# A change to a kernel

A Trainium2 kernel in raw Bass. Each change is traced through the code before it is run; then its result is given, and at the end why.

## The inputs

From the reference program:

~~~python
kernel_name = 'mk_perceiver_d4_seqx_r4_52ba4f'
~~~

The reference program's inputs, by name, type and shape:

~~~text
x: float32 [16, 64, 256]
ctx_1024: float32 [16, 1601, 256]
mask_BxSxS2_bk1: bool [16, 64, 1601]
mask_1xSxS2_ff0: float32 [1, 64, 1601]
L0_attn_wq: float32 [256, 64]
L0_attn_bq: float32 [64]
L0_attn_wqc: float32 [64, 128]
L0_attn_bqc: float32 [128]
L0_attn_wqr: float32 [256, 128]
L0_attn_bqr: float32 [128]
L0_attn_wkv: float32 [256, 64]
L0_attn_bkv: float32 [64]
L0_attn_wkr: float32 [256, 128]
L0_attn_bkr: float32 [128]
L0_attn_wkc: float32 [64, 128]
L0_attn_bkc: float32 [128]
L0_attn_wv: float32 [64, 256]
L0_attn_bv: float32 [256]
L0_attn_wo: float32 [256, 256]
L0_attn_bo: float32 [256]
L0_ffn_Wg: float32 [8, 256]
L0_ffn_W1: float32 [8, 682, 256]
L0_ffn_W2: float32 [8, 682, 256]
L0_ffn_W3: float32 [8, 256, 682]
L1_xattn_Wq: float32 [256, 512]
L1_xattn_Wk: float32 [256, 512]
L1_xattn_Wv: float32 [256, 512]
L1_xattn_Wo: float32 [512, 256]
L1_xattn_bo: float32 [256]
L1_attn_w_qkv: float32 [768, 256]
L1_attn_b_qkv: float32 [768]
L1_attn_w_out: float32 [256, 256]
L1_attn_b_out: float32 [256]
L1_ffn_w1: float32 [1024, 256]
L1_ffn_conv_w: float32 [1024, 1, 3]
L1_ffn_conv_b: float32 [1024]
L1_ffn_w2: float32 [256, 1024]
L2_xattn_kernel_q: float32 [1, 1, 256, 256]
L2_xattn_kernel_k: float32 [1, 1, 256, 256]
L2_xattn_kernel_v: float32 [1, 1, 256, 256]
L2_xattn_bias_q: float32 [256]
L2_xattn_bias_k: float32 [256]
L2_xattn_bias_v: float32 [256]
L2_attn_Wq: float32 [256, 256]
L2_attn_Wk: float32 [256, 256]
L2_attn_Wv: float32 [256, 256]
L2_attn_Wfc: float32 [256, 256]
L2_attn_bfc: float32 [256]
L2_attn_gamma: float32 [256]
L2_attn_beta: float32 [256]
L2_ffn_wg_red: float32 [16, 256]
L2_ffn_wg: float32 [8, 16]
L2_ffn_w1: float32 [8, 256, 1024]
L2_ffn_b1: float32 [8, 1024]
L2_ffn_w2: float32 [8, 1024, 256]
L2_ffn_b2: float32 [8, 256]
L3_attn_cpe1_w: float32 [256, 1, 3]
L3_attn_cpe1_b: float32 [256]
L3_attn_norm1_g: float32 [256]
L3_attn_norm1_b: float32 [256]
L3_attn_in_w: float32 [256, 256]
L3_attn_in_b: float32 [256]
L3_attn_actp_w: float32 [256, 256]
L3_attn_actp_b: float32 [256]
L3_attn_dwc_w: float32 [256, 1, 3]
L3_attn_dwc_b: float32 [256]
L3_attn_qk_w: float32 [256, 512]
L3_attn_qk_b: float32 [512]
L3_attn_lepe_w: float32 [256, 1, 3]
L3_attn_lepe_b: float32 [256]
L3_attn_out_w: float32 [256, 256]
L3_attn_out_b: float32 [256]
L3_attn_cpe2_w: float32 [256, 1, 3]
L3_attn_cpe2_b: float32 [256]
L3_attn_norm2_g: float32 [256]
L3_attn_norm2_b: float32 [256]
L3_attn_fc1_w: float32 [256, 1024]
L3_attn_fc1_b: float32 [1024]
L3_attn_fc2_w: float32 [1024, 256]
L3_attn_fc2_b: float32 [256]
L3_ffn_router_w: float32 [8, 256]
L3_ffn_w1: float32 [8, 256, 1024]
L3_ffn_w2: float32 [8, 1024, 256]
~~~

## The kernel

This version passes the check below. Parts that the changes do not touch are left out, as marked.

~~~python
from contextlib import ExitStack
import numpy as np
import concourse.bass as bass
from concourse import mybir
F32 = mybir.dt.float32
U32 = mybir.dt.uint32
U8 = mybir.dt.uint8
BF16 = mybir.dt.bfloat16
ALU = mybir.AluOpType
ACT = mybir.ActivationFunctionType
AX = mybir.AxisListType
P = 128
B, S, D = 16, 64, 256
M = 1601
TOK = B * S
NT = TOK // P
DC = D // P
# ... lines 18 to 20 left out
BANK = 512
# ... lines 22 to 24 left out
E8 = 8
PAIRS = H16 // 2
PAIR_F = 2 * HD
NEG = -1.0e30
# ... lines 29 to 34 stand in the diff
    ("L0_bq", 1), ("L0_bkv", 1), ("L0_bqc", 1), ("L0_bkc", 1), ("L0_bqr", 1), ("L0_bkr", 1),
    ("L0_bqr_sw", 1), ("L0_bkr_sw", 1), ("L1a_bqk", 4), ("L1f_cw", 24), ("L1f_cb", 8),
# ... lines 37 to 47 left out
class Signal:
    def __init__(self, nc, ctx, name, credit=0):
        self.sem = ctx.enter_context(nc.semaphore(name))
        self.credit = credit
    def at(self, count):
        return count + self.credit
class Kit:
    pass
def give_credits(nc, signals):
    with nc.Block() as block:
        @block.sync
        def _(sp):
            for s in signals:
                if s.credit:
                    sp.sem_inc(s.sem, s.credit)
class Job:
    def __init__(self, groups, by, drain):
        self.groups, self.by, self.drain = groups, by, drain
def matmul_pass(nc, k, jobs, loaded=()):
# ... lines 67 to 69 left out
    for job in jobs:
        if job.by == "act":
            na += 1
            nth.append((k.act_drained, base_a + na))
        else:
            nv += 1
            nth.append((k.dve_drained, base_v + nv))
    with nc.Block() as block:
        @block.tensor
        def _(pe):
            for sem, value in loaded:
                pe.wait_ge(sem, value)
            for j, job in enumerate(jobs):
# ... lines 83 to 93 left out
                last.then_inc(k.filled, 1)
        @block.scalar
        def _(act):
            for j, job in enumerate(jobs):
                if job.by == "act":
                    act.wait_ge(k.filled, base_f + j + 1)
                    job.drain(act, k.ps[:, j % 8, :]).then_inc(k.act_drained, 1)
        @block.vector
        def _(dve):
            for j, job in enumerate(jobs):
                if job.by == "dve":
                    dve.wait_ge(k.filled, base_f + j + 1)
                    job.drain(dve, k.ps[:, j % 8, :]).then_inc(k.dve_drained, 1)
# ... lines 107 to 114 left out
        def _(sp):
            for dst, src in copies:
                sp.dma_start(dst, src).then_inc(k.weights, 16)
# ... lines 118 to 140 left out
        def _(act):
            act.wait_ge(k.ln_step, base + 2 * NT + 1)
            act.activation(k.rstd[:, 1, :], k.rstd[:, 0, :], ACT.Sqrt).then_inc(k.ln_root, 1)
# ... lines 144 to 160 left out
def add_transposed(nc, k, srcT, dst, add=True):
    jobs = []
    for t in range(NT):
        groups = [(lambda bank, c=c: bank[:, c * P:(c + 1) * P], [(srcT[:, c, t * P:(t + 1) * P], None)])
                  for c in range(DC)]
# ... lines 166 to 172 left out
def linear_jobs(wt, xT, kchunks, width, drain, by="act", krows=P):
# ... lines 174 to 182 left out
def residual_linear(nc, k, xT, w, kchunks, bias_row, dst, loaded=(), add=True):
    jobs = []
    for t in range(NT):
        products = [(xT[:, c, t * P:(t + 1) * P], w[:, c, :]) for c in range(kchunks)]
# ... lines 187 to 195 left out
def softmax_cross_attention(nc, k, name, ins, heads16, q_all):
    TPB = PAIRS if heads16 else 4
    U = 2 * TPB
    with ExitStack() as ctx:
        def sb(n, shape, dt=F32):
            return ctx.enter_context(nc.sbuf_tensor(f"{name}_{n}", shape, dt))
        def signal(n, credit=0):
            return Signal(nc, ctx, f"{name}_{n}", credit)
        rows_sb = sb("rows", [P, 2, KT, D])
# ... lines 205 to 218 left out
        loaded = [signal(f"loaded{j}") for j in range(2)]
# ... lines 220 to 225 left out
        t_filled = signal("t_filled", 8)
# ... lines 227 to 233 left out
        S_BANK, T_BANK, O_BANK = 0, 4, 6
        n_loads = 5 if heads16 else 3
# ... lines 236 to 431 left out
        def sb(n, shape, dt=F32):
            return ctx.enter_context(nc.sbuf_tensor(f"{name}_{n}", shape, dt))
        def signal(n, credit=0):
            return Signal(nc, ctx, f"{name}_{n}", credit)
        RPB = (KT + 1) // 2
        NR = 2 * RPB
        rows_sb = sb("rows", [P, 2, KT, D])
# ... lines 439 to 442 left out
        loaded = [signal(f"loaded{j}") for j in range(2)]
# ... lines 444 to 447 left out
        o_taken = signal("o_taken", 2)
# ... lines 449 to 508 left out
            def _(act):
                with act.Fori(0, B // 2) as i:
                    for r in range(NR):
                        act.wait_ge(s_filled.sem, i * (4 * NR) + 4 * (r + 1))
                        act.wait_ge(av_done.sem, i * NR + av_done.at(r - 1))
                        for x, t in enumerate(tiles_of(r)):
                            rows = key_rows(t)
                            act.activation(w_sb[0:rows, r % 2, x, :, :].rearrange("p g (r n) -> p r g n", n=P),
                                           k.ps[0:rows, 0:4, x * D:(x + 1) * D].rearrange(
                                               "p r (g n) -> p r g n", n=P), ACT.Silu).then_inc(s_taken.sem, 1)
# ... lines 519 to 533 left out
        last = dve.scalar_tensor_tensor(out[:, g * 8:(g + 1) * 8, :],
                                        xT[:, g:g + 1, bass.ds(at, S)].broadcast_to((P, 8, S)), scale,
                                        k.blocks8[:].unsqueeze(2).broadcast_to((P, 8, S)), ALU.mult, ALU.mult)
# ... lines 537 to 547 left out
        def sb(n, shape, dt=F32):
            return ctx.enter_context(nc.sbuf_tensor(f"{name}_{n}", shape, dt))
        def signal(n, credit=0):
            return Signal(nc, ctx, f"{name}_{n}", credit)
# ... lines 552 to 558 left out
        loaded = [signal(f"loaded{j}") for j in range(2)]
# ... lines 560 to 575 left out
            def _(sp):
                with sp.Fori(0, B // 2) as i:
                    for j in range(2):
                        sp.wait_ge(av_done.sem, i * 2 + av_done.at(j - 1))
                        sp.dma_start(ctxT[:, j, :, :], ins["ctxT"][i * 2 + j].rearrange("c p n -> p c n")
                                     ).then_inc(loaded[j].sem, 16)
            @block.gpsimd
            def _(pool):
                with pool.Fori(0, B // 2) as i:
                    for j in range(2):
                        pool.wait_ge(av_done.sem, i * 2 + av_done.at(j - 1))
                        pool.tensor_copy(q_sb[:, j, :, :], qT[:, :, bass.ds(i * P + j * S, S)]
                                         ).then_inc(q_ready.sem, 1)
# ... lines 589 to 680 left out
def self_attention(nc, k, name, qT, kT, v_all, attT, softmax, eps=0.0):
    with ExitStack() as ctx:
        def sb(n, shape, dt=F32):
            return ctx.enter_context(nc.sbuf_tensor(f"{name}_{n}", shape, dt))
        def signal(n, credit=0):
            return Signal(nc, ctx, f"{name}_{n}", credit)
# ... lines 687 to 702 left out
        t_filled = signal("t_filled")
# ... lines 704 to 706 left out
        done = signal("done", 1)
        step = signal("step")
        give_credits(nc, [wT_ready, av_done, taken, done])
        with nc.Block() as block:
            @block.gpsimd
            def _(pool):
                with pool.Fori(0, B // 2) as i:
                    for j in range(2):
                        pool.wait_ge(av_done.sem, i * 2 + av_done.at(j - 1))
                        pool.tensor_copy(kb[:, j, :, :], kT[:, :, bass.ds(i * P + j * S, S)]).then_inc(ready.sem, 1)
                        pool.tensor_copy(vb[:, j, :], v_all[:, i * 2 + j, :]).then_inc(ready.sem, 1)
# ... lines 718 to 765 left out
            def _(dve):
                with dve.Fori(0, B // 2) as i:
                    per_body = 8
                    count = [0]
                    def link(ins_):
                        count[0] += 1
                        ins_.then_inc(step.sem, 1)
                        dve.wait_ge(step.sem, i * per_body + count[0])
# ... lines 774 to 779 left out
                    if softmax:
# ... lines 781 to 789 left out
                        for j in range(2):
# ... lines 791 to 793 left out
                            dve.tensor_tensor(w[:, j, :, :], w[:, j, :, :], mxs[:, j, :].unsqueeze(2).broadcast_to(
                                (P, PAIRS, S)), ALU.mult).then_inc(w_ready.sem, 1)
# ... lines 796 to 806 left out
                    for j in range(2):
                        out = attT[:, :, bass.ds(i * P + j * S, S)]
                        dve.wait_ge(av_done.sem, i * 2 + av_done.at(j + 1))
                        dve.wait_ge(done.sem, i * 2 + done.at(j))
# ... lines 811 to 824 left out
                        if softmax:
                            dve.tensor_reduce(out, summed, AX.X, ALU.add).then_inc(done.sem, 1)
                        else:
                            dve.tensor_scalar(den[:], den[:], eps, None, ALU.add)
                            link(dve.tensor_reduce(num[:], summed, AX.X, ALU.add))
# ... lines 830 to 966 stand in the diff
        def _(dve):
            def link(ins_):
                k.n_dve_link += 1
                ins_.then_inc(k.dve_link, 1)
                dve.wait_ge(k.dve_link, k.n_dve_link)
            steps(dve, link)
def scalar_block(nc, k, steps):
    with nc.Block() as block:
        @block.scalar
        def _(act):
            def link(ins_):
                k.n_act_link += 1
                ins_.then_inc(k.act_link, 1)
                act.wait_ge(k.act_link, k.n_act_link)
            steps(act, link)
# ... lines 982 to 994 stand in the diff
            link(dve.max_index(idx[:, t, :], top[:, t, :], logits[:, t, :]))
        link(dve.tensor_copy(idxf[:], idx[:]))
        for r in range(2):
            link(dve.tensor_tensor(hot[:, :, r, :], k.iota8[:].unsqueeze(1).broadcast_to((P, NT, E8)),
                                   idxf[:, :, r:r + 1].broadcast_to((P, NT, E8)), ALU.is_equal))
# ... lines 1000 to 1016 stand in the diff
    matmul_pass(nc, k, [Job(groups, "dve", lambda e, bank: e.tensor_copy(
        logits[:].rearrange("p t e -> p (t e)"), bank[:, 0:NT * E8]))], [loaded])
def conv3(dve, link, out, src, w, bias, batches=B):
# ... lines 1020 to 1024 left out
class Stage:
    def __init__(self, nc, name):
        self.nc, self.name, self.ctx = nc, name, ExitStack()
# ... lines 1028 to 1032 left out
    def sb(self, n, shape, dt=F32):
        return self.ctx.enter_context(self.nc.sbuf_tensor(f"{self.name}_{n}", shape, dt))
# ... lines 1035 to 1040 left out
def stage_L0_attn(nc, k, ins):
    normed(nc, k)
    with Stage(nc, "L0a") as st:
# ... lines 1044 to 1052 left out
        loaded = load_block(nc, k, copies)
# ... lines 1054 to 1059 left out
        for n, bias in (("q", "L0_bq"), ("kv", "L0_bkv")):
            jobs += linear_jobs(w["w" + n], k.xnT, DC, 64, add_bias(k.col(bias), ACT.Gelu)(cT[n]))
        for n in "qk":
            for x, (suffix, table) in enumerate((("", k.rope_cos), ("_sw", k.rope_sin))):
                def drain(e, bank, m, n_, n=n, x=x, suffix=suffix, table=table):
# ... lines 1065 to 1068 left out
                jobs += linear_jobs(w[f"w{n}r{suffix}"], k.xnT, DC, 128, drain, by="dve")
# ... lines 1070 to 1077 left out
        for pair in range(B // 2):
            groups = [(lambda bank, h=h: bank[0:S, h * D:(h + 1) * D],
# ... lines 1080 to 1090 left out
def stage_L0_ffn(nc, k, ins):
    normed(nc, k)
    with Stage(nc, "L0f") as st:
# ... lines 1094 to 1103 stand in the diff
        INNER, HDIM = 512, 64
        IC = INNER // P
        q_ctx = st.sb("q_ctx", [P, B, 2, BANK])
        with Stage(nc, "L1q") as s2:
# ... lines 1108 to 1113 left out
            for h in range(8):
                r = HDIM * (h % 2)
                for f in range(DC):
                    for n in range(NHALF):
                        products = [(wkT[r:r + HDIM, h // 2, f * P:(f + 1) * P],
# ... lines 1119 to 1127 left out
        loaded = load_block(nc, k, [(wv[:], wk(ins["L1x_Wv"])), (wo[:], wk(ins["L1x_Wo"]))])
        accT = st.sb("accT", [P, DC, 8, TOK])
        oT = st.sb("oT", [P, IC, TOK])
        rows = q_ctx[:].rearrange("p b f n -> p b (f n)")
        jobs = []
        for b in range(B):
            for f in range(DC):
                groups = [(lambda bank, t=t: bank[:, t * P:(t + 1) * P],
# ... lines 1136 to 1156 left out
        loaded = load_block(nc, k, [(wqkv[:], wk(ins["L1a_wqkv"])), (wo[:], wk(ins["L1a_wo"]))])
# ... lines 1158 to 1161 left out
        bias = k.col("L1a_bqk")
# ... lines 1163 to 1186 left out
    def steps(dve, link):
        link(dve.tensor_reduce(amax[:], src[:], AX.X, ALU.max, apply_absolute_value=True))
        link(dve.tensor_scalar(amax[:], amax[:], 1e-5, None, ALU.max))
        link(dve.reciprocal(inv[:], amax[:]))
        link(dve.tensor_scalar(sc[:], inv[:], 127.0, None, ALU.mult))
        link(dve.reciprocal(inv[:], sc[:]))
        link(dve.tensor_tensor(src[:], src[:], sc[:].unsqueeze(2).broadcast_to((P, NT, width)), ALU.mult))
        round_clip(dve, link, src[:], -128.0, 127.0)
        link(dve.tensor_tensor(src[:], src[:], inv[:].unsqueeze(2).broadcast_to((P, NT, width)), ALU.mult))
    vector_block(nc, k, steps)
def quantise_weight(nc, k, st, name, w, chunks, width):
    part, mean, sc = (st.sb(name + n, [P, 1]) for n in ("part", "mean", "scale"))
# ... lines 1199 to 1203 left out
    def steps(dve, link):
        link(dve.reciprocal(sc[:], mean[:]))
        link(dve.tensor_scalar(w[:], w[:], sc[:, 0:1], None, ALU.mult))
        round_clip(dve, link, w[:], -1.0, 1.0)
    vector_block(nc, k, steps)
    return mean
def stage_L1_ffn(nc, k, ins):
    HID = 1024
    HC = HID // P
    layer_norm(nc, k, k.x, k.xn, 1e-5)
    with Stage(nc, "L1f") as st:
        w1, w2 = st.sb("w1", [P, DC, HID]), st.sb("w2", [P, HC, D])
        loaded = load_block(nc, k, [(w1[:], wk(ins["L1f_w1"])), (w2[:], wk(ins["L1f_w2"]))])
# ... lines 1217 to 1252 left out
        def _(dve):
            dve.wait_ge(*loaded)
# ... lines 1255 to 1260 left out
        loaded = load_block(nc, k, [
            (wq[:], wk(ins["L2x_wq"])), (wkk[:], wk(ins["L2x_wk"])), (wv[:], wk(ins["L2x_wv"])),
            (maskT[:, 0:KFULL, :], ins["maskT"][0:KFULL * P, :].rearrange("(t p) q -> p t q", p=P)),
            (maskT[0:KREST, KFULL, :], ins["maskT"][KFULL * P:M, :])])
        matmul_pass(nc, k, linear_jobs(wq, k.xnT, DC, D, add_bias(k.col("L2x_bq"), ACT.Relu)(qT)), [loaded])
        relu_cross_attention(nc, k, "L2c", ins, wkk, wv, qT, maskT, loaded)
def stage_L2_attn(nc, k, ins):
    normed(nc, k)
    with Stage(nc, "L2a") as st:
        w = {n: st.sb(n, [P, DC, D]) for n in ("wq", "wk", "wv", "wfc")}
        loaded = load_block(nc, k, [(w[n][:], wk(ins["L2a_" + n])) for n in w])
# ... lines 1272 to 1282 left out
        for t in range(NT):
            products = [(qT[:, c, t * P:(t + 1) * P], kT[:, c, t * P:(t + 1) * P]) for c in range(DC)]
# ... lines 1285 to 1287 left out
        def shift(dve, link):
# ... lines 1289 to 1298 left out
        for n in range(2):
            groups = [(lambda bank, t=t: bank[:, t * P:(t + 1) * P], [(s[:, 4 * n + t, :], None)]) for t in range(4)]
# ... lines 1301 to 1309 left out
        to_features(nc, k, k.xn, k.xnT, scale=k.col("L2a_gamma"), bias=k.col("L2a_beta"))
        residual_linear(nc, k, k.xnT, w["wfc"], DC, "L2a_bfc", k.x)
def stage_L2_ffn(nc, k, ins):
    normed(nc, k)
    with Stage(nc, "L2f") as st:
        GD = 16
        redT, wg = st.sb("redT", [P, DC, GD]), st.sb("wg", [E8, GD])
        wgT = st.sb("wgT", [GD, E8])
        loaded = load_block(nc, k, [(redT[:], wk(ins["L2f_redT"])), (wg[:], ins["L2f_wg"])])
        sq, norm = st.sb("sq", [E8, GD]), st.sb("norm", [E8, 1])
# ... lines 1320 to 1327 stand in the diff
            link(dve.tensor_reduce(norm[:], sq[:], AX.X, ALU.add))
        vector_block(nc, k, squares)
# ... lines 1330 to 1342 left out
        groups = [(lambda bank, t=t: bank[:, t * E8:(t + 1) * E8], [(xr[:, t * P:(t + 1) * P], wgT[:])])
# ... lines 1344 to 1346 left out
        def pick(dve, link):
# ... lines 1348 to 1350 left out
            link(dve.tensor_copy(idxf[:], idx[:]))
            link(dve.tensor_tensor(ex[:], logits[:], top[:, :, 0:1].broadcast_to((P, NT, E8)), ALU.subtract))
# ... lines 1353 to 1366 stand in the diff
        attT = st.sb("attT", [P, DC, TOK])
        silu_cross_attention(nc, k, "L3c", ins, attT)
        add_transposed(nc, k, attT, k.x)
def stage_L3_attn(nc, k, ins):
    normed(nc, k)
    HID = 1024
    with Stage(nc, "L3a") as st:
# ... lines 1374 to 1376 left out
        loaded = load_block(nc, k, [(w[n][:], wk(ins["L3a_" + n])) for n in w])
# ... lines 1378 to 1389 left out
        add_transposed(nc, k, u, tok, add=False)
        layer_norm(nc, k, tok, tok, 1e-5)
        to_features(nc, k, tok, k.xnT, scale=k.col("L3_n1g"), bias=k.col("L3_n1b"))
# ... lines 1393 to 1402 left out
        with Stage(nc, "L3q") as s2:
# ... lines 1404 to 1454 left out
            for c in range(DC):
                for n in range(NHALF):
                    groups = [(lambda bank, b=b: bank[:, b * S:(b + 1) * S],
# ... lines 1458 to 1480 left out
        add_transposed(nc, k, u, tok, add=False)
        vector_block(nc, k, lambda dve, link: link(dve.tensor_tensor(k.x[:], k.x[:], tok[:], ALU.add)))
        layer_norm(nc, k, tok, tok, 1e-5)
        to_features(nc, k, tok, k.xnT, scale=k.col("L3_n2g"), bias=k.col("L3_n2b"))
# ... lines 1485 to 1487 left out
CAPACITY = int(1.25 * TOK / E8 * 2)
def stage_L3_ffn(nc, k, ins):
    normed(nc, k)
    with Stage(nc, "L3f") as st:
# ... lines 1492 to 1516 stand in the diff
    p = np.arange(P)
# ... lines 1518 to 1523 left out
    t["causal_rows"] = np.where(np.arange(S)[None] > p[:, None] % S, NEG, 0.0)
# ... lines 1525 to 1531 stand in the diff
    t["rope_cos"] = np.cos(ang)
# ... lines 1533 to 1542 left out
    return np.concatenate([np.asarray(t[n], np.float32).reshape(P, w) for n, w in CONSTS], axis=1)
def build(nc, ins, out, stages=STAGES):
    with ExitStack() as ctx:
        k = Kit()
        def sb(name, shape, dt=F32):
            return ctx.enter_context(nc.sbuf_tensor(name, shape, dt))
        def sem(name):
            return ctx.enter_context(nc.semaphore(name))
        k.ps = ctx.enter_context(nc.psum_tensor("ps", [P, 8, BANK], F32))
        k.x, k.xn, k.xnT = sb("x", [P, NT, D]), sb("xn", [P, NT, D]), sb("xnT", [P, DC, TOK])
        k.stats, k.mv, k.rstd = sb("stats", [P, NT, 6]), sb("mv", [P, NT, 2]), sb("rstd", [P, 3, NT])
        consts = sb("consts_sb", [P, N_CONST])
        def table(name):
            names = [n for n, _ in CONSTS]
# ... lines 1557 to 1563 stand in the diff
        k.ones_row = k.ones64
        cols, rows = sb("cols_sb", [P, NCOLS]), sb("rows_sb", [1, len(ROWS), D])
        k.col = lambda n: cols[:, COL_AT[n][0]:COL_AT[n][0] + COL_AT[n][1]]
        k.row = lambda n: rows[0:1, ROWS.index(n), :]
        k.filled, k.act_drained, k.dve_drained = sem("filled"), sem("act_drained"), sem("dve_drained")
# ... lines 1569 to 1574 stand in the diff
            def _(sp):
                sp.dma_start(k.x[:], ins["x"].rearrange("(t p) d -> p t d", p=P)).then_inc(k.start, 16)
# ... lines 1577 to 1583 stand in the diff
            @block.sync
            def _(sp):
                sp.dma_start(out.rearrange("(t p) d -> p t d", p=P), k.x[:]).then_inc(k.stored, 16)
                sp.wait_ge(k.stored, 16)
# ... lines 1588 to 1650 left out
    ins = {n[3:]: nc.dram_tensor(n, x.shape, mybir.dt.from_np(x.dtype), kind="ExternalInput").ap()
           for n, x in arrays.items()}
# ... lines 1653 to 1656 left out
~~~

## The check

Each version is built for the chip and then run in the instruction-level simulator with its race detector on. The run must end, and the outputs must be finite and agree with the reference within bounds. A version can fail by a data race, a semaphore race, a deadlock, NaN or inf, wrong values, a read of memory that it has not written, or a refusal by the build. The simulator fills memory that was never written with NaN and refuses most reads of bytes that still belong to an earlier tile.

## Change 1, to the kernel above

~~~diff
--- before.py
+++ after.py
@@ -29,6 +29,7 @@
 START = 64
 CHUNKS = [(c, min(BANK, M - c)) for c in range(0, M, BANK)]
 NCH = len(CHUNKS)
+ZERO_PARTS = 3
 def key_rows(t):
     return P if t < KFULL else KREST
 COLS = [
@@ -830,137 +831,244 @@
                             link(dve.reciprocal(den[:], den[:]))
                             dve.tensor_tensor(out, num[:], den[:], ALU.mult).then_inc(done.sem, 1)
                     assert count[0] == per_body
-def experts(nc, k, name, w_in, w_gate, w_out, hidden, gates, b_in=None, b_out=None):
+def expert_tiles(choices):
+    return (TOK * choices + E8 * (P - 1)) // P
+def place_tokens(nc, k, st, hot, choices, kept=None):
+    W = choices * E8
+    tiles = expert_tiles(choices)
+    count = st.sb("count", [P, NT + 1, W])
+    row, row_u = st.sb("row", [P, NT, choices]), st.sb("row_u", [P, NT, choices], U32)
+    total, used = st.sb("total", [P, E8]), st.sb("used", [P, E8])
+    pairwise, before = st.sb("pairwise", [P, E8, E8]), st.sb("before", [P, E8])
+    shift = st.sb("shift", [P, W])
+    past, owner = st.sb("past", [P, tiles, E8]), st.sb("owner", [P, tiles])
+    owner_u = st.sb("owner_u", [P, tiles], U32)
+    groups = []
+    for t in range(NT + 1):
+        products = [(k.ones64[:], hot[:, s, :]) for s in range(t)]
+        if t < NT:
+            products.append((k.upto[:], hot[:, t, :]))
+        groups.append((lambda bank, t=t: bank[:, t * W:(t + 1) * W], products))
+    matmul_pass(nc, k, [Job(groups, "dve", lambda e, bank: e.tensor_copy(
+        count[:].rearrange("p t w -> p (t w)"), bank[:, 0:(NT + 1) * W]))])
+    def over_e(ap, n):
+        return ap.unsqueeze(2).broadcast_to((P, n, E8))
+    def along(ap, n):
+        return ap.unsqueeze(1).broadcast_to((P, n, E8))
+    def steps(dve, link):
+        link(dve.tensor_reduce(total[:], count[:, NT, :].rearrange("p (r e) -> p e r", e=E8), AX.X, ALU.add))
+        link(dve.tensor_scalar(before[:], k.iota[:, 0:E8], float(P), None, ALU.mult))
+        link(dve.tensor_tensor(pairwise[:], over_e(total[:], E8), along(before[:], E8), ALU.is_gt))
+        link(dve.tensor_reduce(used[:], pairwise[:], AX.X, ALU.add))
+        link(dve.tensor_tensor(pairwise[:], over_e(k.iota[:, 0:E8], E8), along(k.iota[:, 0:E8], E8), ALU.is_gt))
+        link(dve.tensor_tensor(pairwise[:], pairwise[:], along(used[:], E8), ALU.mult))
+        link(dve.tensor_reduce(before[:], pairwise[:], AX.X, ALU.add))
+        link(dve.tensor_tensor(used[:], used[:], before[:], ALU.add))
+        link(dve.tensor_tensor(past[:], along(used[:], tiles), over_e(k.iota[:, 0:tiles], tiles), ALU.is_le))
+        link(dve.tensor_reduce(owner[:], past[:], AX.X, ALU.add))
+        link(dve.tensor_scalar(owner[:], owner[:], float(E8 - 1), None, ALU.min))
+        link(dve.tensor_copy(owner_u[:], owner[:]))
+        for r in range(choices):
+            link(dve.tensor_scalar(shift[:, r * E8:(r + 1) * E8], before[:], float(P), -1.0, ALU.mult, ALU.add))
+        if choices > 1:
+            link(dve.tensor_tensor(shift[:, E8:W], shift[:, E8:W], count[:, NT, 0:E8], ALU.add))
+        if kept is not None:
+            within = st.sb("within", [P, NT, W])
+            link(dve.tensor_scalar(within[:], count[:, 0:NT, :], float(CAPACITY), None, ALU.is_le))
+            link(dve.tensor_tensor(within[:], within[:], hot, ALU.mult))
+            link(dve.tensor_reduce(kept, within[:].rearrange("p t (r e) -> p t r e", e=E8), AX.X, ALU.add))
+        link(dve.tensor_tensor(count[:, 0:NT, :], count[:, 0:NT, :],
+                               shift[:].unsqueeze(1).broadcast_to((P, NT, W)), ALU.add))
+        link(dve.tensor_tensor(count[:, 0:NT, :], count[:, 0:NT, :], hot, ALU.mult))
+        link(dve.tensor_reduce(row[:], count[:, 0:NT, :].rearrange("p t (r e) -> p t r e", e=E8), AX.X, ALU.add))
+        link(dve.tensor_copy(row_u[:], row[:]))
+    vector_block(nc, k, steps)
+    return row_u, owner_u
+def experts(nc, k, name, w_in, w_gate, w_out, hidden, rows, owner, gates, choices, b_in=None, b_out=None):
+    gated = w_gate is not None
     MT = (hidden + P - 1) // P
     HW = [min(P, hidden - m * P) for m in range(MT)]
+    full_w2 = hidden % P == 0
+    tiles = expert_tiles(choices)
+    whole = hidden // P
+    sent = None
     with ExitStack() as ctx:
         def sb(n, shape, dt=F32):
             return ctx.enter_context(nc.sbuf_tensor(f"{name}_{n}", shape, dt))
         def signal(n, credit=0):
             return Signal(nc, ctx, f"{name}_{n}", credit)
         w1 = sb("w1", [P, 2, DC, hidden])
-        wg = sb("wg", [P, 2, DC, hidden]) if w_gate is not None else None
+        wg = sb("wg", [P, 2, DC, hidden]) if gated else None
         w2 = sb("w2", [P, 2, MT, D])
         b1 = sb("b1", [P, 2, MT]) if b_in is not None else None
         b2 = sb("b2", [1, 2, D]) if b_out is not None else None
-        hid = sb("hid", [P, 2, MT, BANK])
-        sig = sb("sig", [P, 2, BANK]) if w_gate is not None else None
-        gcol = sb("gcol", [P, 2, NT])
-        gated = w_gate is not None
+        tokens = sb("tokens", [P, 2, D])
+        tokT = sb("tokT", [P, 2, DC, P])
+        sig = sb("sig", [P, 2, P]) if gated else None
+        hid = sb("hid", [P, 2, MT, P])
+        y = sb("y", [P, 2, D])
+        n_loads = 2 + gated + (not full_w2) + (b_in is not None) + (b_out is not None)
         RING = 2 if gated else 4
-        loaded = [signal(f"loaded{j}") for j in range(2)]
-        g_ready = signal("g_ready")
+        tok_loaded = signal("tok_loaded")
+        w_loaded = [signal(f"w_loaded{j}") for j in range(2)]
+        t_filled = signal("t_filled", 1)
+        t_taken = signal("t_taken")
         h_filled = signal("h_filled")
-        sig_done = signal("sig_done")
-        h_taken = signal("h_taken", 4)
-        o_filled = signal("o_filled", 20)
-        o_taken = signal("o_taken", 16)
-        give_credits(nc, [h_taken, o_filled, o_taken])
-        HB = 4 * MT
-        full_w2 = HW[-1] == P
-        n_loads = 2 + gated + (not full_w2) + (b_in is not None) + (b_out is not None)
-        ORDER = [("h", 0), ("h", 1), ("o", 0), ("h", 2), ("o", 1), ("h", 3), ("o", 2), ("o", 3)]
+        sig_done = signal("sig_done") if gated else None
+        h_taken = signal("h_taken", RING)
+        o_filled = signal("o_filled", 2)
+        o_taken = signal("o_taken", 2)
+        y_stored = signal("y_stored", 32)
+        scattered = signal("scattered")
+        give_credits(nc, [t_filled, h_taken, o_filled, o_taken, y_stored])
+        with nc.Block() as block:
+            @block.gpsimd
+            def _(pool):
+                pool.wait_ge(k.zeroed, 16 * ZERO_PARTS)
+                for t in range(NT):
+                    for r in range(choices):
+                        pool.indirect_dma_start(k.sorted_in, bass.IndirectOffsetOnAxis(rows[:, t, r:r + 1], 0),
+                                                k.xn[:, t, :], None).then_inc(scattered.sem, 16)
+                pool.wait_ge(scattered.sem, 16 * NT * choices)
+        def over_tiles(engine, body):
+            with engine.Fori(0, tiles // 2) as i:
+                for j in range(2):
+                    body(i, j)
+            if tiles % 2:
+                body(tiles // 2, 0)
         with nc.Block() as block:
             @block.sync
             def _(sp):
-                with sp.Fori(0, E8 // 2) as i:
+                def body(i, j):
+                    n = i * 2 + j
+                    e = nc.values_load(owner[0:1, bass.ds(n, 1)], [mybir.EngineType.SP], min_val=0, max_val=E8 - 1,
+                                       skip_runtime_bounds_check_because="place_tokens clamps it to 0..7")
+                    sp.wait_ge(o_filled.sem, i * 2 + o_filled.at(j - 1))
+                    sp.sem_inc(k.tick, 1)
+                    sp.dma_start(tokens[:, j, :], k.sorted_in[bass.ds(n * P, P), :]).then_inc(tok_loaded.sem, 16)
+                    done = w_loaded[j].sem
+                    sp.dma_start(w1[:, j, :, :], w_in[e].rearrange("(c p) n -> p c n", p=P)).then_inc(done, 16)
+                    if gated:
+                        sp.dma_start(wg[:, j, :, :], w_gate[e].rearrange("(c p) n -> p c n", p=P)).then_inc(done, 16)
+                    if b_in is not None:
+                        sp.dma_start(b1[:, j, :], b_in[e]).then_inc(done, 16)
+                    if b_out is not None:
+                        sp.dma_start(b2[:, j, :], b_out[e]).then_inc(done, 16)
+                    sp.dma_start(w2[:, j, 0:whole, :],
+                                 w_out[e][0:whole * P, :].rearrange("(c p) n -> p c n", p=P)).then_inc(done, 16)
+                    if not full_w2:
+                        sp.dma_start(w2[0:HW[-1], j, whole, :], w_out[e][whole * P:hidden, :]).then_inc(done, 16)
+                over_tiles(sp, body)
+            @block.tensor
+            def _(pe):
+                def transposes(i, j):
+                    pe.wait_ge(tok_loaded.sem, i * 32 + (16 * j + 16))
+                    pe.sem_inc(k.tick, 1)
+                    for c in range(DC):
+                        last = pe.transpose(k.ps[:, 4 + j, c * P:(c + 1) * P], tokens[:, j, c * P:(c + 1) * P],
+                                            k.ident[:])
+                    last.then_inc(t_filled.sem, 1)
+                def body(i, j, more=True):
+                    pe.wait_ge(t_taken.sem, i * 2 + (j + 1))
+                    pe.wait_ge(w_loaded[j].sem, i * (16 * n_loads) + 16 * n_loads)
+                    for m in range(MT):
+                        job = j * MT + m
+                        pe.wait_ge(h_taken.sem, i * (2 * MT) + h_taken.at(job - RING + 1))
+                        for x, w in enumerate((w1, wg) if gated else (w1,)):
+                            bank = (2 * (job % 2) + x) if gated else job % 4
+                            for c in range(DC):
+                                last = pe.matmul(k.ps[0:HW[m], bank, 0:P], w[:, j, c, m * P:m * P + HW[m]],
+                                                 tokT[:, j, c, :], start=(c == 0), stop=(c == DC - 1))
+                        last.then_inc(h_filled.sem, 1)
+                    if more:
+                        transposes(i + (j == 1), 1 - j)
+                    pe.wait_ge(o_taken.sem, i * 2 + o_taken.at(j - 1))
+                    for m in range(MT):
+                        pe.wait_ge(h_taken.sem, i * (2 * MT) + h_taken.at(j * MT + m + 1))
+                        last = pe.matmul(k.ps[:, 6 + j, 0:D], hid[0:HW[m], j, m, :], w2[0:HW[m], j, m, :],
+                                         start=(m == 0), stop=(m == MT - 1 and b2 is None))
+                    if b2 is not None:
+                        last = pe.matmul(k.ps[:, 6 + j, 0:D], k.ones_row[0:1, :], b2[0:1, j, :],
+                                         start=False, stop=True)
+                    last.then_inc(o_filled.sem, 1)
+                transposes(0, 0)
+                with pe.Fori(0, tiles // 2) as i:
                     for j in range(2):
-                        e = i * 2 + j
-                        sp.wait_ge(o_filled.sem, i * 16 + o_filled.at(8 * (j + 1) - 16))
-                        sp.dma_start(w1[:, j, :, :], w_in[e].rearrange("(c p) n -> p c n", p=P)
-                                     ).then_inc(loaded[j].sem, 16)
+                        body(i, j)
+                body(tiles // 2, 0, False)
+            @block.scalar
+            def _(act):
+                def body(i, j):
+                    act.wait_ge(o_filled.sem, i * 2 + o_filled.at(j - 1))
+                    act.sem_inc(k.tick, 1)
+                    for m in range(MT):
+                        job = j * MT + m
+                        act.wait_ge(h_filled.sem, i * (2 * MT) + (job + 1))
                         if gated:
-                            sp.dma_start(wg[:, j, :, :], w_gate[e].rearrange("(c p) n -> p c n", p=P)
-                                         ).then_inc(loaded[j].sem, 16)
-                        whole = hidden // P
-                        sp.dma_start(w2[:, j, 0:whole, :],
-                                     w_out[e, 0:whole * P, :].rearrange("(c p) n -> p c n", p=P)
-                                     ).then_inc(loaded[j].sem, 16)
-                        if not full_w2:
-                            sp.dma_start(w2[0:HW[-1], j, whole, :], w_out[e, whole * P:hidden, :]
-                                         ).then_inc(loaded[j].sem, 16)
-                        if b_in is not None:
-                            sp.dma_start(b1[:, j, :], b_in[e]).then_inc(loaded[j].sem, 16)
-                        if b_out is not None:
-                            sp.dma_start(b2[:, j, :], b_out[e]).then_inc(loaded[j].sem, 16)
+                            act.wait_ge(h_taken.sem, i * (2 * MT) + h_taken.at(job - 1))
+                            act.activation(sig[0:HW[m], job % 2, :], k.ps[0:HW[m], 2 * (job % 2), 0:P],
+                                           ACT.Silu).then_inc(sig_done.sem, 1)
+                        else:
+                            bias = b1[:, j, m:m + 1] if b1 is not None else 0.0
+                            act.activation(hid[:, j, m, :], k.ps[:, job % 4, 0:P], ACT.Gelu, bias=bias
+                                           ).then_inc(h_taken.sem, 1)
+                over_tiles(act, body)
+            @block.vector
+            def _(dve):
+                def take_transposed(i, j):
+                    dve.wait_ge(t_filled.sem, i * 2 + t_filled.at(j + 1))
+                    dve.tensor_copy(tokT[:, j, :, :].rearrange("p c n -> p (c n)"), k.ps[:, 4 + j, 0:D]
+                                    ).then_inc(t_taken.sem, 1)
+                def body(i, j, more=True):
+                    if gated:
+                        dve.wait_ge(o_filled.sem, i * 2 + o_filled.at(j - 1))
+                        dve.sem_inc(k.tick, 1)
+                        for m in range(MT):
+                            job = j * MT + m
+                            dve.wait_ge(sig_done.sem, i * (2 * MT) + (job + 1))
+                            dve.tensor_tensor(hid[0:HW[m], j, m, :], sig[0:HW[m], job % 2, :],
+                                              k.ps[0:HW[m], 2 * (job % 2) + 1, 0:P], ALU.mult
+                                              ).then_inc(h_taken.sem, 1)
+                    if more:
+                        take_transposed(i + (j == 1), 1 - j)
+                    dve.wait_ge(y_stored.sem, i * 32 + y_stored.at(16 * (j - 1)))
+                    dve.wait_ge(o_filled.sem, i * 2 + o_filled.at(j + 1))
+                    dve.tensor_copy(y[:, j, :], k.ps[:, 6 + j, 0:D]).then_inc(o_taken.sem, 1)
+                take_transposed(0, 0)
+                with dve.Fori(0, tiles // 2) as i:
+                    for j in range(2):
+                        body(i, j)
+                body(tiles // 2, 0, False)
             @block.gpsimd
             def _(pool):
-                with pool.Fori(0, E8 // 2) as i:
-                    for j in range(2):
-                        pool.wait_ge(o_taken.sem, i * 16 + o_taken.at(8 * (j + 1) - 16))
-                        pool.tensor_copy(gcol[:, j, :], gates[:, i * 2 + j, :]).then_inc(g_ready.sem, 1)
-            @block.tensor
-            def _(pe):
-                with pe.Fori(0, E8 // 2) as i:
-                    for what, p in ORDER:
-                        j, n = p // 2, p % 2
-                        if what == "h":
-                            if n == 0:
-                                pe.wait_ge(loaded[j].sem, i * 16 * n_loads + 16 * n_loads)
-                            for m in range(MT):
-                                job = p * MT + m
-                                pe.wait_ge(h_taken.sem, i * HB + h_taken.at(job - RING + 1))
-                                for x, w in enumerate((w1, wg) if gated else (w1,)):
-                                    bank = (2 * (job % 2) + x) if gated else job % 4
-                                    for c in range(DC):
-                                        last = pe.matmul(k.ps[0:HW[m], bank, :], w[:, j, c, m * P:m * P + HW[m]],
-                                                         k.xnT[:, c, n * BANK:(n + 1) * BANK],
-                                                         start=(c == 0), stop=(c == DC - 1))
-                                last.then_inc(h_filled.sem, 1)
-                        else:
-                            pe.wait_ge(h_taken.sem, i * HB + h_taken.at((p + 1) * MT))
-                            for tt in range(4):
-                                job = p * 4 + tt
-                                pe.wait_ge(o_taken.sem, i * 16 + o_taken.at(job - 3))
-                                for m in range(MT):
-                                    last = pe.matmul(k.ps[:, 4 + tt, 0:D], hid[0:HW[m], n, m, tt * P:(tt + 1) * P],
-                                                     w2[0:HW[m], j, m, :], start=(m == 0),
-                                                     stop=(m == MT - 1 and b2 is None))
-                                if b2 is not None:
-                                    last = pe.matmul(k.ps[:, 4 + tt, 0:D], k.ones_row[0:1, :], b2[0:1, j, :],
-                                                     start=False, stop=True)
-                                last.then_inc(o_filled.sem, 1)
-            @block.scalar
-            def _(act):
-                with act.Fori(0, E8 // 2) as i:
-                    for p in range(4):
-                        j, n = p // 2, p % 2
-                        for m in range(MT):
-                            job = p * MT + m
-                            act.wait_ge(h_filled.sem, i * HB + (job + 1))
-                            if gated:
-                                act.wait_ge(h_taken.sem, i * HB + h_taken.at(job - 1))
-                                act.activation(sig[0:HW[m], job % 2, :], k.ps[0:HW[m], 2 * (job % 2), :],
-                                               ACT.Silu).then_inc(sig_done.sem, 1)
-                            else:
-                                if m == 0:
-                                    act.wait_ge(o_filled.sem, i * 16 + o_filled.at(4 * (p - 2) + 4))
-                                bias = b1[:, j, m:m + 1] if b1 is not None else 0.0
-                                act.activation(hid[:, n, m, :], k.ps[:, job % 4, :], ACT.Gelu, bias=bias
-                                               ).then_inc(h_taken.sem, 1)
+                def body(i, j):
+                    pool.wait_ge(o_taken.sem, i * 2 + o_taken.at(j + 1))
+                    pool.sem_inc(k.tick, 1)
+                    pool.dma_start(k.sorted_out[bass.ds((i * 2 + j) * P, P), :], y[:, j, :]
+                                   ).then_inc(y_stored.sem, 16)
+                over_tiles(pool, body)
+                pool.wait_ge(y_stored.sem, y_stored.at(16 * tiles))
+    with ExitStack() as ctx:
+        back = ctx.enter_context(nc.sbuf_tensor(f"{name}_back", [P, NT, choices, D], F32))
+        fetched = Signal(nc, ctx, f"{name}_fetched")
+        with nc.Block() as block:
+            @block.gpsimd
+            def _(pool):
+                for t in range(NT):
+                    for r in range(choices):
+                        pool.indirect_dma_start(back[:, t, r, :], None, k.sorted_out,
+                                                bass.IndirectOffsetOnAxis(rows[:, t, r:r + 1], 0)
+                                                ).then_inc(fetched.sem, 16)
             @block.vector
             def _(dve):
-                with dve.Fori(0, E8 // 2) as i:
-                    for what, p in ORDER:
-                        j, n = p // 2, p % 2
-                        if what == "h":
-                            for m in range(MT if gated else 0):
-                                job = p * MT + m
-                                if m == 0:
-                                    dve.wait_ge(o_filled.sem, i * 16 + o_filled.at(4 * (p - 2) + 4))
-                                dve.wait_ge(sig_done.sem, i * HB + (job + 1))
-                                dve.tensor_tensor(hid[0:HW[m], n, m, :], sig[0:HW[m], job % 2, :],
-                                                  k.ps[0:HW[m], 2 * (job % 2) + 1, :], ALU.mult
-                                                  ).then_inc(h_taken.sem, 1)
-                        else:
-                            for tt in range(4):
-                                job, t = p * 4 + tt, 4 * n + tt
-                                if job % 8 == 0:
-                                    dve.wait_ge(g_ready.sem, i * 2 + (j + 1))
-                                dve.wait_ge(o_filled.sem, i * 16 + o_filled.at(job + 1))
-                                dve.wait_ge(o_taken.sem, i * 16 + o_taken.at(job - 7))
-                                dve.scalar_tensor_tensor(k.x[:, t, :], k.ps[:, 4 + tt, 0:D], gcol[:, j, t:t + 1],
-                                                         k.x[:, t, :], ALU.mult, ALU.add).then_inc(o_taken.sem, 1)
+                for r in range(choices):
+                    for t in range(NT):
+                        dve.wait_ge(fetched.sem, 16 * NT * choices)
+                        if r:
+                            dve.wait_ge(k.dve_link, k.n_dve_link + t + 1)
+                        dve.scalar_tensor_tensor(k.x[:, t, :], back[:, t, r, :], gates[:, t, r:r + 1],
+                                                 k.x[:, t, :], ALU.mult, ALU.add).then_inc(k.dve_link, 1)
+        k.n_dve_link += NT * choices
 def vector_block(nc, k, steps):
     with nc.Block() as block:
         @block.vector
@@ -982,13 +1090,10 @@
 def add_bias(col, func):
     return lambda out: lambda e, bank, m, n: e.activation(
         out[0:bank.shape[0], m, n * BANK:(n + 1) * BANK], bank, func, bias=col[0:bank.shape[0], m:m + 1])
-def top2_gates(nc, k, sb, gates, logits, top, keep=None):
-    idx = sb("idx", [P, NT, 8], U32)
-    idxf = sb("idxf", [P, NT, 8])
-    hot = sb("hot", [P, NT, 2, E8])
-    gap = sb("gap", [P, NT])
-    g2 = sb("g2", [P, NT, 2])
-    part = sb("part", [P, NT, 2, E8])
+def top2_gates(nc, k, st, logits, top, kept=None):
+    idx, idxf = st.sb("idx", [P, NT, 8], U32), st.sb("idxf", [P, NT, 8])
+    hot = st.sb("hot", [P, NT, 2, E8])
+    gap, g2 = st.sb("gap", [P, NT]), st.sb("g2", [P, NT, 2])
     def first(dve, link):
         for t in range(NT):
             link(dve.max(top[:, t, :], logits[:, t, :]))
@@ -1000,17 +1105,15 @@
         link(dve.tensor_tensor(gap[:], top[:, :, 1], top[:, :, 0], ALU.subtract))
     vector_block(nc, k, first)
     scalar_block(nc, k, lambda act, link: link(act.activation(g2[:, :, 1], gap[:], ACT.Exp)))
-    if keep is not None:
-        keep(hot)
+    rows, owner = place_tokens(nc, k, st, hot[:].rearrange("p t r e -> p t (r e)"), 2, kept)
     def second(dve, link):
         link(dve.tensor_scalar(gap[:], g2[:, :, 1], 1.0, None, ALU.add))
         link(dve.reciprocal(g2[:, :, 0], gap[:]))
         link(dve.tensor_tensor(g2[:, :, 1], g2[:, :, 1], g2[:, :, 0], ALU.mult))
-        for r in range(2):
-            link(dve.tensor_tensor(part[:, :, r, :], hot[:, :, r, :],
-                                   g2[:, :, r:r + 1].broadcast_to((P, NT, E8)), ALU.mult))
-        link(dve.tensor_tensor(gates[:].rearrange("p e t -> p t e"), part[:, :, 0, :], part[:, :, 1, :], ALU.add))
+        if kept is not None:
+            link(dve.tensor_tensor(g2[:], g2[:], kept, ALU.mult))
     vector_block(nc, k, second)
+    return rows, owner, g2
 def router_logits(nc, k, wgT, logits, loaded):
     groups = [(lambda bank, t=t: bank[:, t * E8:(t + 1) * E8],
                [(k.xnT[:, c, t * P:(t + 1) * P], wgT[:, c, :]) for c in range(DC)]) for t in range(NT)]
@@ -1094,10 +1197,9 @@
         wgT = st.sb("wgT", [P, DC, E8])
         loaded = load_block(nc, k, [(wgT[:], wk(ins["L0_Wg"]))])
         logits, top = st.sb("logits", [P, NT, E8]), st.sb("top", [P, NT, E8])
-        gates = st.sb("gates", [P, E8, NT])
         router_logits(nc, k, wgT, logits, loaded)
-        top2_gates(nc, k, st.sb, gates, logits, top)
-        experts(nc, k, "L0e", ins["L0_W1"], ins["L0_W2"], ins["L0_W3"], 682, gates)
+        rows, owner, gates = top2_gates(nc, k, st, logits, top)
+        experts(nc, k, "L0e", ins["L0_W1"], ins["L0_W2"], ins["L0_W3"], 682, rows, owner, gates, 2)
 def stage_L1_cross(nc, k, ins):
     normed(nc, k)
     with Stage(nc, "L1x") as st:
@@ -1320,8 +1422,7 @@
         xr = st.sb("xr", [GD, TOK])
         logits, top = st.sb("logits", [P, NT, E8]), st.sb("top", [P, NT, 8])
         idx, idxf = st.sb("idx", [P, NT, 8], U32), st.sb("idxf", [P, NT, 8])
-        ex, score = st.sb("ex", [P, NT, E8]), st.sb("score", [P, NT])
-        gates = st.sb("gates", [P, E8, NT])
+        ex, score = st.sb("ex", [P, NT, E8]), st.sb("score", [P, NT, 1])
         vector_wait(nc, k, loaded)
         def squares(dve, link):
             link(dve.tensor_tensor(sq[:], wg[:], wg[:], ALU.mult))
@@ -1353,14 +1454,14 @@
         vector_block(nc, k, pick)
         scalar_block(nc, k, lambda act, link: link(act.activation(ex[:], ex[:], ACT.Exp)))
         def score_gates(dve, link):
-            link(dve.tensor_reduce(score[:], ex[:], AX.X, ALU.add))
-            link(dve.reciprocal(score[:], score[:]))
+            link(dve.tensor_reduce(score[:, :, 0], ex[:], AX.X, ALU.add))
+            link(dve.reciprocal(score[:, :, 0], score[:, :, 0]))
             link(dve.tensor_tensor(ex[:], k.iota8[:].unsqueeze(1).broadcast_to((P, NT, E8)),
                                    idxf[:, :, 0:1].broadcast_to((P, NT, E8)), ALU.is_equal))
-            link(dve.tensor_tensor(gates[:].rearrange("p e t -> p t e"), ex[:],
-                                   score[:].unsqueeze(2).broadcast_to((P, NT, E8)), ALU.mult))
         vector_block(nc, k, score_gates)
-        experts(nc, k, "L2e", ins["L2f_w1"], None, ins["L2f_w2"], 1024, gates, ins["L2f_b1"], ins["L2f_b2"])
+        rows, owner = place_tokens(nc, k, st, ex[:], 1)
+        experts(nc, k, "L2e", ins["L2f_w1"], None, ins["L2f_w2"], 1024, rows, owner, score, 1,
+                ins["L2f_b1"], ins["L2f_b2"])
 def stage_L3_cross(nc, k, ins):
     normed(nc, k)
     with Stage(nc, "L3x") as st:
@@ -1492,25 +1593,14 @@
         wgT = st.sb("wgT", [P, DC, E8])
         loaded = load_block(nc, k, [(wgT[:], wk(ins["L3f_router"]))])
         logits, top = st.sb("logits", [P, NT, E8]), st.sb("top", [P, NT, E8])
-        gates = st.sb("gates", [P, E8, NT])
+        kept = st.sb("kept", [P, NT, 2])
         router_logits(nc, k, wgT, logits, loaded)
-        def keep(hot):
-            W = 2 * E8
-            count = st.sb("count", [P, NT, W])
-            groups = []
-            flat = hot[:].rearrange("p t r e -> p t (r e)")
-            for t in range(NT):
-                products = [(k.ones64[:], flat[:, s, :]) for s in range(t)] + [(k.upto[:], flat[:, t, :])]
-                groups.append((lambda bank, t=t: bank[:, t * W:(t + 1) * W], products))
-            matmul_pass(nc, k, [Job(groups, "dve", lambda e, bank: e.tensor_scalar(
-                count[:].rearrange("p t w -> p (t w)"), bank[:, 0:NT * W], float(CAPACITY), None, ALU.is_le))])
-            vector_block(nc, k, lambda dve, link: link(dve.tensor_tensor(flat, flat, count[:], ALU.mult)))
-        top2_gates(nc, k, st.sb, gates, logits, top, keep)
-        experts(nc, k, "L3e", ins["L3f_w1"], None, ins["L3f_w2"], 1024, gates)
+        rows, owner, gates = top2_gates(nc, k, st, logits, top, kept[:])
+        experts(nc, k, "L3e", ins["L3f_w1"], None, ins["L3f_w2"], 1024, rows, owner, gates, 2)
 STAGES = [stage_L0_cross, stage_L0_attn, stage_L0_ffn, stage_L1_cross, stage_L1_attn, stage_L1_ffn,
           stage_L2_cross, stage_L2_attn, stage_L2_ffn, stage_L3_cross, stage_L3_attn, stage_L3_ffn]
 CONSTS = [("ident", P), ("ones64", P), ("parity", 2), ("blocks8", 8), ("same_head", P), ("causal_rows", S),
-          ("causal_keys", S), ("causal_tile", P), ("upto", P), ("iota8", E8),
+          ("causal_keys", S), ("causal_tile", P), ("upto", P), ("iota", 24),
           ("rope_cos", S), ("rope_sin", S), ("rotation", DC * P)]
 N_CONST = sum(w for _, w in CONSTS)
 def constants():
@@ -1525,7 +1615,7 @@
     t["causal_keys"] = (p[:, None] % S <= np.arange(S)[None])
     t["causal_tile"] = np.where((p[:, None] // S == p[None] // S) & (p[None] <= p[:, None]), 0.0, NEG)
     t["upto"] = (p[:, None] <= p[None])
-    t["iota8"] = np.broadcast_to(np.arange(E8)[None], (P, E8))
+    t["iota"] = np.broadcast_to(np.arange(24)[None], (P, 24))
     half = P // 2
     inv = (np.float32(1.0) / np.float32(10000.0) ** (np.arange(0, P, 2, dtype=np.float32) / np.float32(P)))
     ang = (np.arange(S, dtype=np.float32)[None] * inv[p % half][:, None]).astype(np.float32)
@@ -1557,7 +1647,8 @@
             at = sum(w for _, w in CONSTS[:names.index(name)])
             return consts[:, at:at + CONSTS[names.index(name)][1]]
         k.ident, k.ones64, k.parity, k.blocks8 = table("ident"), table("ones64"), table("parity"), table("blocks8")
-        k.same_head, k.upto, k.iota8 = table("same_head"), table("upto"), table("iota8")
+        k.same_head, k.upto, k.iota = table("same_head"), table("upto"), table("iota")
+        k.iota8 = k.iota[:, 0:E8]
         k.causal_rows, k.causal_keys, k.causal_tile = table("causal_rows"), table("causal_keys"), table("causal_tile")
         k.rope_cos, k.rope_sin = table("rope_cos"), table("rope_sin")
         k.rotation = table("rotation").rearrange("p (c n) -> p c n", n=P)
@@ -1569,6 +1660,9 @@
         k.weights, k.ln_step, k.ln_root = sem("weights"), sem("ln_step"), sem("ln_root")
         k.dve_link, k.act_link, k.start, k.stored = sem("dve_link"), sem("act_link"), sem("start"), sem("stored")
         k.tick = sem("tick")
+        k.sorted_in = nc.dram_tensor("sorted_in", (expert_tiles(2) * P, D), F32).ap()
+        k.sorted_out = nc.dram_tensor("sorted_out", (expert_tiles(2) * P, D), F32).ap()
+        k.zeroed, k.zeros_made = sem("zeroed"), sem("zeros_made")
         k.n_filled = k.n_act = k.n_dve = k.n_weights = k.n_ln = k.n_root = k.n_dve_link = k.n_act_link = 0
         with nc.Block() as block:
             @block.sync
@@ -1577,7 +1671,16 @@
                 sp.dma_start(consts[:], ins["consts"]).then_inc(k.start, 16)
                 sp.dma_start(cols[:], ins["cols"]).then_inc(k.start, 16)
                 sp.dma_start(rows[:], ins["rows"]).then_inc(k.start, 16)
+                sp.wait_ge(k.zeros_made, 1)
+                for part in range(ZERO_PARTS):
+                    n = min(NT, expert_tiles(2) - part * NT)
+                    sp.dma_start(k.sorted_in.rearrange("(t p) d -> p t d", p=P)[:, part * NT:part * NT + n, :],
+                                 k.xn[:, 0:n, :]).then_inc(k.zeroed, 16)
                 sp.wait_ge(k.start, START)
+                sp.wait_ge(k.zeroed, 16 * ZERO_PARTS)
+            @block.vector
+            def _(dve):
+                dve.memset(k.xn[:], 0.0).then_inc(k.zeros_made, 1)
         for stage in stages:
             stage(nc, k, ins)
         with nc.Block() as block:
~~~

### Trace

1. Hunks in order.
   - `ZERO_PARTS = 3` is added.
   - `expert_tiles` and `place_tokens` are new: `count`, `shift`, `past`, `owner_u`, `row_u`.
   - `experts` is rewritten: scatter to `sorted_in`, a loop over tiles (PSUM banks 0-3 hidden, 4-5 transposes, 6-7 outputs), `sorted_out`, gather, weighted add into `k.x`. Its semaphores are `tok_loaded`, `w_loaded[j]`, `t_filled`, `t_taken`, `h_*`, `sig_done` if gated, `o_*`, `y_stored`, `scattered`, `fetched`.
   - `top2_gates` returns `rows, owner, g2`.
   - The L0 and L3 ffn callers pass those; the L2 ffn caller passes `rows, owner` from `place_tokens` and its own `score`.
   - `iota8` becomes `iota` of width 24.
   - `build` adds DRAM `sorted_in` and `sorted_out`, `k.zeroed`, `k.zeros_made`, and a memset of `k.xn`.

2. Sizes. `expert_tiles(2)` = (2048 + 1016)//128 = 23 and `expert_tiles(1)` = 2040//128 = 15. `iota[:, 0:23]` fits 24 columns. The zeroing parts are 8, 8 and min(8, 23-16) = 7, covering all 23 tiles. `k.iota8 = k.iota[:, 0:E8]` keeps the old name for its remaining readers.

3. Does `place_tokens` form valid rows? The group t = NT sums all tokens, giving totals. `used` counts p with total > 128p, which is ceil(total/128). `before` is the exclusive prefix. `shift` is 128*before - 1, plus choice 0's totals for choice 1; `count` is inclusive, so a row is base + rank - 1. Rows are distinct and below 23*128. `count` needs 9*16 = 144 columns of one bank. Every DVE step goes through `link`, so reads after writes are waited for. This closes.

4. Could the scatter meet unwritten or unordered bytes? The vector engine memsets `k.xn`, SP waits `zeros_made` 1, issues three DMAs, and waits `zeroed` 48. Pool also waits 48 before scattering, then waits `scattered` for the full 16*NT*choices. These are waits for totals, so mixed completions do no harm. Every padded row was zeroed once and later holds finite older tokens.

5. Tile loop, PSUM and `tokT`. Tile n uses j = n % 2.
   - Transposes for n+1 go to bank 4+(1-j) after the hidden matmuls of n. Body n waits `t_taken` >= n+1, so the bank's former content has been copied out.
   - DVE waits `t_filled` >= n+2 with credit 1, which is met after n+1 transposes.
   - DVE rewrites `tokT[1-j]` only after PE passed the hidden matmuls of n-1; the Trainium skill states that matmuls complete in program order.
   - Output bank 6+j waits `o_taken` >= n+1 with credit 2, so tile n-2 was taken.
   - For 682, MT = 6 and HW ends at 42; for 1024, MT = 8. Both are even, so `job % 2` alternates consistently, and 8 fits `job % 4`.
   
   No conflict appears.

6. Deadlock? SP at n waits `o_filled` >= n+1 with credit 2, so tiles 0 and 1 start at once, and tile 2 after tile 0's output. PE body 0 needs token tiles 0 and 1 and weights 0. DVE takes transpose 0 before body 0, multiplies, takes transpose 1, then waits output 0. The gated `h_taken` chain has RING 2 with one DVE increment per job. The last body with `more=False` asks for no further transposes. All waits are satisfiable.

7. Now the counts on DMA semaphores. For weights, `w_loaded[j]` has one semaphore per slot, and tile n+2's loads are issued only after `o_filled` of n, which PE raises after waiting for all of tile n's loads. Nothing of two tiles mixes there.

8. For tokens the line is `sp.dma_start(tokens[:, j, :], ...).then_inc(tok_loaded.sem, 16)` with one `tok_loaded` for both slots. PE waits `i * 32 + (16 * j + 16)`: 16 for tile 0, 32 for tile 1, 48 for tile 2. Can two of these loads be in flight before the wait for 16 passes? SP's guard at n=0 is `o_filled` >= 1 and at n=1 is >= 2, both met by the credit of 2. So load 0 and load 1 are issued without any wait between for load 0's landing. The Trainium skill on DMA states that each engine posts its own +1, that completion is not FIFO per issuing engine, and that two DMAs in flight sharing a semaphore let a wait for 16 be met by the second's early increments. So `pe.wait_ge(tok_loaded.sem, 16)` can be satisfied by a mixture.

9. Does another line order them? Between the two token DMAs SP issues weight DMAs on `w_loaded[0]`, then the next `values_load` and the credited wait; none waits on load 0. PE's `w_loaded` wait comes after the transposes of tile 0. Nothing closes it. In the middle, at n=12, SP needs `o_filled` >= 13, meaning tile 10 finished. PE reached tile 10's output matmuls after issuing tile 11's transposes, so load 11 was already waited for; loads 12 and 13 can overlap only if PE's wait for 12 is behind. Body 11 waits for load 12 before output 11, and SP's n=13 needs tile 11's output, so later trips are ordered. The exposure is the first pair.

10. `y_stored` the same way. DVE at n waits 32 + 16(n-1) = 16n+16: at n=2 this is 48, the credit 32 plus one store. Store 1 is issued by Pool once `o_taken` shows y[1] copied; DVE finishes that copy just before body 2. Pool issues store 1 with no wait on store 0's `y_stored`. Both may be in flight while DVE waits 48, and increments of store 1 can help reach it before store 0 has finished reading `y[:, 0, :]`. This repeats on every trip: at n=12 the wait is 208 with stores 10 and 11 possibly open. Again no line orders them.

11. The remaining part. Pool's final wait for `y_stored.at(16 * tiles)` is a total. The gather waits `fetched` for its full total, and the r=1 add waits `k.dve_link` for the matching r=0 add. `owner` is clamped to 7, so weight indexing stays in range.

12. Weighing. Arithmetic, banks, initialisation and liveness close. The shared `tok_loaded` at its first wait, met on the first expert stage, and the shared `y_stored` on each trip are waits that different DMAs' increments can meet. The structure is there on every run for `tok_loaded`, so the race detector should report a semaphore race first; a data race on `tokens` or `y` is its consequence.

Verdict before the run: it fails with a semaphore race (chance of passing: 14 in 100).

### Result

The version failed with a semaphore race.

~~~text
SemaphoreRace: SP (I-3291) increments semaphore 140:L0e_tok_loaded from 16 to 32 and is not ordered after PE (I-3327)'s wait for it >= 16, which can be met by SP (I-3261) (incremented it to 16) and also by this update: on hardware the wait may pass after either.
~~~

## Trying a fix

Steps 8 and 9 found this: I-3261 and I-3291 are the first two `tokens` loads, I-3327 is PE's wait for 16. Each slot needs its own `tok_loaded`, counted in 16s. Step 10's `y_stored` has the same slip and is split too, 16 credits each.

~~~diff
--- before.py
+++ after.py
@@ -910,5 +910,5 @@
         n_loads = 2 + gated + (not full_w2) + (b_in is not None) + (b_out is not None)
         RING = 2 if gated else 4
-        tok_loaded = signal("tok_loaded")
+        tok_loaded = [signal(f"tok_loaded{j}") for j in range(2)]
         w_loaded = [signal(f"w_loaded{j}") for j in range(2)]
         t_filled = signal("t_filled", 1)
@@ -919,7 +919,7 @@
         o_filled = signal("o_filled", 2)
         o_taken = signal("o_taken", 2)
-        y_stored = signal("y_stored", 32)
+        y_stored = [signal(f"y_stored{j}", 16) for j in range(2)]
         scattered = signal("scattered")
-        give_credits(nc, [t_filled, h_taken, o_filled, o_taken, y_stored])
+        give_credits(nc, [t_filled, h_taken, o_filled, o_taken, *y_stored])
         with nc.Block() as block:
             @block.gpsimd
@@ -946,5 +946,5 @@
                     sp.wait_ge(o_filled.sem, i * 2 + o_filled.at(j - 1))
                     sp.sem_inc(k.tick, 1)
-                    sp.dma_start(tokens[:, j, :], k.sorted_in[bass.ds(n * P, P), :]).then_inc(tok_loaded.sem, 16)
+                    sp.dma_start(tokens[:, j, :], k.sorted_in[bass.ds(n * P, P), :]).then_inc(tok_loaded[j].sem, 16)
                     done = w_loaded[j].sem
                     sp.dma_start(w1[:, j, :, :], w_in[e].rearrange("(c p) n -> p c n", p=P)).then_inc(done, 16)
@@ -963,5 +963,5 @@
             def _(pe):
                 def transposes(i, j):
-                    pe.wait_ge(tok_loaded.sem, i * 32 + (16 * j + 16))
+                    pe.wait_ge(tok_loaded[j].sem, i * 16 + 16)
                     pe.sem_inc(k.tick, 1)
                     for c in range(DC):
@@ -1032,5 +1032,5 @@
                     if more:
                         take_transposed(i + (j == 1), 1 - j)
-                    dve.wait_ge(y_stored.sem, i * 32 + y_stored.at(16 * (j - 1)))
+                    dve.wait_ge(y_stored[j].sem, i * 16 + y_stored[j].at(0))
                     dve.wait_ge(o_filled.sem, i * 2 + o_filled.at(j + 1))
                     dve.tensor_copy(y[:, j, :], k.ps[:, 6 + j, 0:D]).then_inc(o_taken.sem, 1)
@@ -1046,7 +1046,8 @@
                     pool.sem_inc(k.tick, 1)
                     pool.dma_start(k.sorted_out[bass.ds((i * 2 + j) * P, P), :], y[:, j, :]
-                                   ).then_inc(y_stored.sem, 16)
+                                   ).then_inc(y_stored[j].sem, 16)
                 over_tiles(pool, body)
-                pool.wait_ge(y_stored.sem, y_stored.at(16 * tiles))
+                for j in range(2):
+                    pool.wait_ge(y_stored[j].sem, y_stored[j].at(16 * ((tiles + 1 - j) // 2)))
     with ExitStack() as ctx:
         back = ctx.enter_context(nc.sbuf_tensor(f"{name}_back", [P, NT, choices, D], F32))
~~~

Load n+2 is issued only after output n, which PE reaches after waiting for load n, so no slot has two loads open. Store n+2 follows the copy that waited for store n. The final waits count 12 and 11 stores for 23 tiles, 8 and 7 for 15. Two more semaphores are held. The remaining risk is a fault that the early stop hid, in the indirect DMAs or in a later stage. Chance of passing: 80 in 100.

The patched version stopped with an error in the simulator.

~~~text
RuntimeError: Attempt to update semaphore #151 L0e_y_stored0 in software dma but it must start at 0 and instead its value is 16
~~~

### A second try, on top of the first

The first fault is no longer reported: the run reached the store of `y`, behind PE's wait for `tokens`, and stopped on another fault that it had hidden. A DMA issued from Pool is a software DMA, and its semaphore must hold 0 when the first one uses it; the Trainium skill's DMA page has the same rule. `give_credits` had raised `L0e_y_stored0` to 16. The change itself set this off with `signal("y_stored", 32)`; the first patch kept a credit of 16 per slot. Here the credit only lets the wait before the first store of each slot be for a count already met. With one semaphore per slot and no credit, DVE waits for `i * 16`, which is 0 on trip 0 and then exactly the earlier stores of that slot. `y_stored` is the only credited signal that a printed DMA in `experts` increments.

~~~diff
--- before.py
+++ after.py
@@ -919,7 +919,7 @@
         o_filled = signal("o_filled", 2)
         o_taken = signal("o_taken", 2)
-        y_stored = [signal(f"y_stored{j}", 16) for j in range(2)]
+        y_stored = [signal(f"y_stored{j}") for j in range(2)]
         scattered = signal("scattered")
-        give_credits(nc, [t_filled, h_taken, o_filled, o_taken, *y_stored])
+        give_credits(nc, [t_filled, h_taken, o_filled, o_taken])
         with nc.Block() as block:
             @block.gpsimd
~~~

Both semaphores start at 0, and `at` then adds nothing, so DVE's wait and Pool's final waits shrink by the removed credit alone. A wait for 0 on trip 0 passes at once, and the slot's first store follows it through `o_taken`, so it adds no race. The last counts stay 192 and 176 for 23 tiles. What remains is a fault hidden further on, in the final gather or a later expert stage. Chance of passing: 82 in 100.

The patched version passed the check.

The runs confirm the per-slot counts and the uncredited `y_stored`; the patched version was not run on a chip. The patch cures the fault: each wait now counts one slot's loads or stores, and no overlap is given up, since both slots may still be in flight. The second try's "stay" holds only for the stores' own counts: for 23 tiles Pool's final waits fell from 208 and 192 to 192 and 176. No further printed place needs the mend.

## Why change 1 failed

The first message reports that PE's wait for 16 may pass after either load's update. The DMA page named above gives the reason: up to 16 engines each post their own +1, so a mixture of two DMAs can reach 16 before the first has landed. The page reports stale reads on trn2 from this, so a chip could transpose stale bytes of `tokens`.

Before the change `experts` used `loaded[j]`, one semaphore per slot, and its credited signals were raised by compute engines, never by a DMA. That also kept it clear of the second rule, which the second message and the same page give: a semaphore must be 0 at the first software DMA that uses it.

The trace in hindsight. The forecast was right, for the right cause. Step 8 decided it: guards of 1 and 2 against a credit of 2, with a first wait for 16. Step 9 correctly confines `tok_loaded` to the first pair; at n=13 SP needs 14, so 12 outputs.

Steps 10 and 12 say of `y_stored` "This repeats on every trip" and "on each trip". In trip 0 the waits are 16 and 32, both met by the credit of 32 alone, so exposure starts at n=2 with 48.

Step 10 uses the credit of 32 in its arithmetic and misses that a semaphore raised by Pool's DMA may not start with one. The second message shows this for a credit of 16; the same start at 0 rules out 32.

No run shows the `y_stored` race as a separate failure; the patched version no longer has it. The patched version keeps the tile loop's bank and hidden-ring waits, so steps 5 and 6 stand for them.

To carry over. When the loads or stores of two slots raise one semaphore, check whether the second DMA can be issued before a wait that counts only the first has passed, as where credits alone meet the issuing guard. If so, use one semaphore per slot, wait for the first before issuing the second, or wait for the total of both. Give no credit to a semaphore that a software DMA (one issued from Pool) increments: it must be 0 at the first such DMA that uses it, and the simulator reported this here.
